# A change to a kernel

A Trainium2 kernel in raw Bass. Each change is traced through the code before it is run; then its result is given, and at the end why.

## The inputs

From the reference program:

~~~python
kernel_name = 'mk_sandwich_d1_jaxref_r8_d1d55c'
~~~

The reference program's inputs, by name, type and shape:

~~~text
L0_attn_x: float32 [4, 1024, 128]
L0_attn_W_dq: float32 [128, 32]
L0_attn_W_uq: float32 [32, 128]
L0_attn_W_dkv: float32 [128, 32]
L0_attn_W_uk: float32 [32, 128]
L0_attn_W_uv: float32 [32, 128]
L0_attn_W_o: float32 [128, 128]
L0_ffn_wqkv: float32 [2, 128, 1536]
L0_ffn_q_scale: float32 [2, 64]
L0_ffn_k_scale: float32 [2, 64]
L0_ffn_wo: float32 [2, 512, 128]
L0_ffn_ln_g: float32 [2, 128]
L0_ffn_ln_b: float32 [2, 128]
L0_ffn_w1: float32 [2, 128, 682]
L0_ffn_b1: float32 [2, 682]
L0_ffn_w2: float32 [2, 341, 128]
L0_ffn_b2: float32 [2, 128]
~~~

## The kernel

This version passes the check below. Parts that the changes do not touch are left out, as marked.

~~~python
from contextlib import ExitStack
import numpy as np
import concourse.bass as bass
from concourse import mybir
F32 = mybir.dt.float32
BF16 = mybir.dt.bfloat16
ALU = mybir.AluOpType
ACT = mybir.ActivationFunctionType
AX = mybir.AxisListType
B, S, D = 4, 1024, 128
P = 128
NT = B * S // P
TB = S // P
NCH = NT // 4
NH, DK, DC = 16, 8, 32
HG = 4
NG = NH // HG
NPAIR = 9
ROWS = NPAIR * DK
KROWS = 96
NM = 3 * HG
VA = DK + 1
VPAD = 32 - VA
SCALE0 = float(1.0 / np.sqrt(np.float32(DK)))
NEG = -1e30
EPS = 1e-5
DEPTH, HEADS, DH, WIN = 2, 8, 64, 64
INNER = HEADS * DH
QK_SCALE = 8.0
KEYS = 3 * WIN
HID = int(D * 4 * 2 / 3)
HC = 114
HCS = [HC, HC, HID - 2 * HC]
def ge(eng, sem, count):
    if isinstance(count, int) and count <= 0:
        return
    eng.wait_ge(sem, count)
def carry_wait(dve, sb):
    dve.memset(sb["spare"], 0.0)
GROUP_LOADS = 4
# ... lines 41 to 48 left out
def project(nc, io, sb):
    with ExitStack() as ctx:
        def tile(name, shape, dt=F32):
            return ctx.enter_context(nc.sbuf_tensor(name, shape, dt))
        def sem(name):
            return ctx.enter_context(nc.semaphore(name))
# ... lines 55 to 64 left out
        psT = ctx.enter_context(nc.psum_tensor("p_psT", [P, 2, 512], F32))
        psC = ctx.enter_context(nc.psum_tensor("p_psC", [P, 2, 512], F32))
        psQK = ctx.enter_context(nc.psum_tensor("p_psQK", [P, 2, 512], F32))
        psV = ctx.enter_context(nc.psum_tensor("p_psV", [P, 512], F32))
# ... lines 69 to 79 left out
        def _(sp):
            sp.dma_start(sb["x"][:, 0:4, :], x_v[:, 0:4, :]).then_inc(x_first, 16)
            sp.dma_start(sb["x"][:, 4:NT, :], x_v[:, 4:NT, :]).then_inc(x_rest, 16)
            sp.dma_start(sb["ks"][ROWS:KROWS, :, :, :], io["c_sel"]).then_inc(sb["const_in"], 16)
            for dst, src in ((sb["ident_b"], io["c_ident_b"]), (sb["mask_q"], io["c_mask_q"]), (sb["mask_k"], io["c_mask_k"])):
                sp.dma_start(dst, src).then_inc(sb["const_in"], 16)
            def send(pair, par):
                c = pair * 2 + par
                sp.wait_ge(parts_done, 2 * c + 2)
                cols = slice(512 * par, 512 * par + 512)
                for a in range(3):
                    sp.dma_start(io["q_parts"][pair, :, a, :, :, cols].rearrange("g d j n -> g (d j) n"),
                                 parts[:, par, 0, a, :]).then_inc(parts_out[par], 16)
                    sp.dma_start(io["k_parts"][pair, :, :, a, :, cols].rearrange("g d j n -> (g d) j n"),
                                 parts[:, par, 1, a, :]).then_inc(parts_out[par], 16)
            send(0, 0)
            send(0, 1)
            for par in range(2):
                sp.wait_ge(parts_out[par], 16 * 6)
            sp.wait_ge(v_copied, 2)
            load_group(sp, io, sb, 0, 0)
            with sp.Fori(1, NCH // 2) as pair:
                for par in range(2):
                    send(pair, par)
        @block.scalar
        def _(act):
            loads = [(sb["ident"], io["c_ident"]), (sb["w_down"][:, 0:DC], io["W_dq"]), (sb["w_down"][:, DC:2 * DC], io["W_dkv"]),
                     (w_given[0:DC, :], io["W_uq"]), (w_given[DC:2 * DC, :], io["W_uk"]),
                     (sb["w_ukv"][DC:2 * DC, D:2 * D], io["W_uv"])]
            for dst, src in loads:
                act.dma_start(dst, src).then_inc(w_in, 16)
            def copy_xnT(c, par):
                act.wait_ge(xnT_done, c + 1)
                ge(act, c_done, c - 1)
                act.activation(xnT[:, par, :], psT[:, par, :], ACT.Copy).then_inc(xnT_copied, 1)
            def copy_c(c, par):
                act.wait_ge(c_done, c + 1)
                ge(act, v_done, c - 1)
                act.activation(cT[:, par, :], psC[0:2 * DC, par, :], ACT.Copy).then_inc(c_copied, 1)
            def copy_v(c, par):
                act.wait_ge(v_done, c + 1)
                for g in range(NG):
                    src = psV[:, :].rearrange("p (t g j d) -> p g t j d", t=4, g=NG, j=HG)[:, g]
                    dst = sb["v_all"][:, g, bass.ts(c, 4), :].rearrange("p t (j a) -> p t j a", a=VA)[:, :, :, 0:DK]
                    i = act.activation(dst, src, ACT.Copy)
                i.then_inc(v_copied, 1)
            copy_xnT(0, 0)
            copy_c(0, 0)
            def step(c, par):
                copy_xnT(c + 1, 1 - par)
                if isinstance(c, int) and c == 0:
                    act.wait_ge(ones_set, 3)
                copy_v(c, par)
                copy_c(c + 1, 1 - par)
            step(0, 0)
            step(1, 1)
            with act.Fori(1, NCH // 2 - 1) as pair:
                for par in range(2):
                    step(pair * 2 + par, par)
            step(NCH - 2, 0)
            copy_v(NCH - 1, 1)
        @block.gpsimd
        def _(pool):
            pool.memset(sb["mhalf"], -0.5).then_inc(ones_set, 1)
            pool.memset(sb["eps"], EPS).then_inc(ones_set, 1)
            def powers(c, par):
                pool.wait_ge(mean_done, c + 1)
                ge(pool, xn_done, c - 1)
                pool.tensor_tensor(ve[:, par, :], mv[:, par, :, 1], sb["eps"][:, 0:4], ALU.add).then_inc(var_done, 1)
                pool.wait_ge(var_done, c + 1)
                pool.tensor_tensor(rstd[:, par, :], ve[:, par, :], sb["mhalf"][:, 0:4], ALU.pow).then_inc(rstd_done, 1)
            pool.wait_ge(ones_set, 2)
            powers(0, 0)
            powers(1, 1)
            with pool.Fori(1, NCH // 2) as pair:
                for par in range(2):
                    powers(pair * 2 + par, par)
        @block.vector
        def _(dve):
            def mean(c, par):
                for t in range(4):
                    i = dve.bn_stats(stats[:, par, t, :], sb["x"][:, c * 4 + t, :])
                i.then_inc(stats_done, 1)
                dve.wait_ge(stats_done, c + 1)
                ge(dve, xn_done, c - 1)
                ge(dve, rstd_done, c - 1)
                carry_wait(dve, sb)
                for t in range(4):
                    i = dve.bn_aggr(mv[:, par, t, :], stats[:, par, t, :])
                i.then_inc(mean_done, 1)
            def norm(c, par):
                dve.wait_ge(rstd_done, c + 1)
                ge(dve, xnT_done, c - 1)
                for t in range(4):
                    i = dve.tensor_scalar(xn[:, par, t, :], sb["x"][:, c * 4 + t, :], mv[:, par, t, 0:1],
                                          rstd[:, par, t:t + 1], ALU.subtract, ALU.mult)
                i.then_inc(xn_done, 1)
            def cut(c, par, w):
                if w == 0 and (not isinstance(c, int) or c >= 2):
                    dve.wait_ge(parts_out[par], (c - par) * (8 * 6))
                dve.wait_ge(qk_done, 2 * c + w + 1)
                dve.tensor_copy(parts[:, par, w, 0, :], psQK[:, w, :]).then_inc(hi_done, 1)
                dve.wait_ge(hi_done, 2 * c + w + 1)
                dve.tensor_tensor(rem[:, par, w, :], psQK[:, w, :], parts[:, par, w, 0, :], ALU.subtract).then_inc(rem1_done, 1)
                dve.wait_ge(rem1_done, 2 * c + w + 1)
                dve.tensor_copy(parts[:, par, w, 1, :], rem[:, par, w, :]).then_inc(mid_done, 1)
                dve.wait_ge(mid_done, 2 * c + w + 1)
                dve.tensor_tensor(parts[:, par, w, 2, :], rem[:, par, w, :], parts[:, par, w, 1, :], ALU.subtract).then_inc(parts_done, 1)
            dve.wait_ge(x_first, 16)
            mean(0, 0)
            norm(0, 0)
            dve.wait_ge(w_in, 16 * 6)
            for rows, dst in ((slice(0, DC), sb["w_uq"][0:DC, :]), (slice(DC, 2 * DC), sb["w_ukv"][DC:2 * DC, 0:D])):
                dve.tensor_copy(dst.rearrange("p (g d j) -> p g d j", g=NG, j=HG),
                                w_given[rows, :].rearrange("p (g j d) -> p g d j", g=NG, j=HG)).then_inc(w_turned, 1)
            dve.memset(sb["v_all"][:, :, :, :], 1.0).then_inc(ones_set, 1)
            dve.wait_ge(x_rest, 16)
            mean(1, 1)
            norm(1, 1)
            mean(2, 0)
            def step(c, par):
                cut(c, par, 0)
                if not isinstance(c, int) or c + 2 < NCH:
                    norm(c + 2, par)
                if not isinstance(c, int) or c + 3 < NCH:
                    mean(c + 3, 1 - par)
                cut(c, par, 1)
            step(0, 0)
            step(1, 1)
            with dve.Fori(1, NCH // 2 - 2) as pair:
                for par in range(2):
                    step(pair * 2 + par, par)
            for c in range(NCH - 4, NCH):
                step(c, c % 2)
        @block.tensor
        def _(pe):
            pe.wait_ge(w_in, 16 * 6)
            pe.wait_ge(w_turned, 2)
            def transposes(c, par):
                pe.wait_ge(xn_done, c + 1)
                ge(pe, xnT_copied, c - 1)
                for t in range(4):
                    i = pe.transpose(psT[:, par, t * P:(t + 1) * P], xn[:, par, t, :], sb["ident"])
                i.then_inc(xnT_done, 1)
            def latents(c, par):
                pe.wait_ge(xnT_copied, c + 1)
                ge(pe, c_copied, c - 1)
                pe.matmul(psC[0:2 * DC, par, :], sb["w_down"], xnT[:, par, :], start=True, stop=True).then_inc(c_done, 1)
            def heads(c, par):
                pe.wait_ge(c_copied, c + 1)
                ge(pe, rem1_done, 2 * c - 1)
                pe.matmul(psQK[:, 0, :], sb["w_uq"][0:DC, :], cT[0:DC, par, :], start=True, stop=True).then_inc(qk_done, 1)
                ge(pe, rem1_done, 2 * c)
                pe.matmul(psQK[:, 1, :], sb["w_ukv"][DC:2 * DC, 0:D], cT[DC:2 * DC, par, :], start=True, stop=True).then_inc(qk_done, 1)
                ge(pe, v_copied, c)
                for t in range(4):
                    i = pe.matmul(psV[:, t * P:(t + 1) * P], cT[DC:2 * DC, par, t * P:(t + 1) * P],
                                  sb["w_ukv"][DC:2 * DC, D:2 * D], start=True, stop=True)
                i.then_inc(v_done, 1)
            transposes(0, 0)
            latents(0, 0)
            def step(c, par):
                transposes(c + 1, 1 - par)
                heads(c, par)
                latents(c + 1, 1 - par)
            step(0, 0)
            step(1, 1)
            with pe.Fori(1, NCH // 2 - 1) as pair:
                for par in range(2):
                    step(pair * 2 + par, par)
            step(NCH - 2, 0)
            heads(NCH - 1, 1)
MAX_UNITS = [(i, j, kc) for i in range(TB) for j in range(HG) for kc in range(i // 4 + 1)]
EXP_GROUPS = [(qc, kt) for qc in range(2) for kt in range(4 * qc + 4)]
NMU, NEG_ = len(MAX_UNITS), len(EXP_GROUPS)
NEU = NEG_ * HG
NM_A = sum(1 for i, _, _ in MAX_UNITS if i < 4)
assert NMU == NEU
def attend(nc, io, sb):
    with ExitStack() as ctx:
        def tile(name, shape, dt=F32):
            return ctx.enter_context(nc.sbuf_tensor(name, shape, dt))
        def sem(name):
            return ctx.enter_context(nc.semaphore(name))
# ... lines 264 to 273 left out
        psM = ctx.enter_context(nc.psum_tensor("a_psM", [P, 3, 512], F32))
        psE = ctx.enter_context(nc.psum_tensor("a_psE", [P, 3, 512], F32))
        psO = ctx.enter_context(nc.psum_tensor("a_psO", [P, 2, 512], F32))
# ... lines 277 to 283 left out
        C_MAX, C_EXP, C_AV, C_O, C_T, C_R = 3, 3, 3, 2, 2, 2
        block = ctx.enter_context(nc.Block())
        NSTAGE = B * NG
        @block.sync
        def _(sp):
            def send_maxima(s, g, half):
                sp.wait_ge(nm_copied, 2 * s + half + 1)
                cols = slice(512 * half, 512 * half + 512)
                sp.dma_start(qs[ROWS:ROWS + NM, g, :, cols], nmT[:, cols].unsqueeze(1).broadcast_to((NM, HG, 512))).then_inc(nm_in[half], 16)
            for g in range(1, NG):
                load_group(sp, io, sb, 0, g)
            for par in range(2):
                sp.wait_ge(sb["parts_out"][par], 16 * 6 * (NCH // 2))
            send_maxima(0, 0, 0)
            with sp.Fori(0, B - 1) as b:
                for g in range(NG):
                    e = b * NG + g
                    send_maxima(e, g, 1)
                    send_maxima(e + 1, (g + 1) % NG, 0)
                    sp.wait_ge(av_done, e * NEG_ + NEG_ + C_AV)
                    load_group(sp, io, sb, b + 1, g)
            for g in range(NG):
                e = (B - 1) * NG + g
                send_maxima(e, g, 1)
                if g < NG - 1:
                    send_maxima(e + 1, g + 1, 0)
            for half in range(2):
                sp.wait_ge(nm_in[half], 16 * NSTAGE)
        @block.gpsimd
        def _(pool):
            for g in range(NG):
                pool.memset(vs[g][:, TB * HG * VA:], 0.0).then_inc(pad_set, 1)
# ... lines 316 to 409 left out
        def _(act):
            def exps(e, n):
                qc, kt = EXP_GROUPS[n]
                w = 512 * (qc + 1) - max(512 * qc, kt * P)
                act.wait_ge(av_done, e * NEG_ + (n + 1))
                for j in range(HG):
                    u = n * HG + j
                    act.wait_ge(score_ready, e * NEU + (u + 1))
                    act.activation(prob[n % 3][:, j, 0:w], psE[:, u % 3, 0:w], ACT.Exp, scale=SCALE0).then_inc(exp_done, 1)
            def copy_maxima(s, half):
                act.wait_ge(nm_T, 2 * s + half + 1)
                if not isinstance(s, int) or s > 0:
                    act.wait_ge(nm_in[half], 16 * s)
                cols = slice(512 * half, 512 * half + 512)
                act.activation(nmT[:, cols], psOb[0:NM, half, 0:512], ACT.Copy).then_inc(nm_copied, 1)
            def copy_outputs(e, qc):
                act.wait_ge(av_done, e * NEG_ + (4 if qc == 0 else NEG_) + C_AV)
                act.wait_ge(o_T, 2 * e + qc - 1 + C_T)
                act.activation(oT[:, qc, :], psO[:, qc, :], ACT.Copy).then_inc(o_copied, 1)
            def slot(e, first, more):
                for n in range(NEG_):
                    exps(e, n)
                    if n == 0 and not first:
                        copy_outputs(e - 1, 1)
                    if n == 1:
                        copy_maxima(e, 1)
                    if n == 4:
                        copy_outputs(e, 0)
                    if n == 6 and more:
                        copy_maxima(e + 1, 0)
            copy_maxima(0, 0)
            slot(0, True, True)
            with act.Fori(0, B - 1) as b:
                for k in range(1, NG + 1):
                    slot(b * NG + k, False, True)
            for g in range(1, NG):
                slot((B - 1) * NG + g, False, g < NG - 1)
            copy_outputs(NSTAGE - 1, 1)
        @block.vector
        def _(dve):
            dve.memset(spare[:, 0:1], 0.0).then_inc(max_read, C_MAX)
            dve.memset(spare[:, 1:2], 0.0).then_inc(exp_done, C_EXP)
            dve.memset(spare[:, 2:3], 0.0).then_inc(av_done, C_AV)
            dve.memset(spare[:, 3:4], 0.0).then_inc(o_copied, C_O)
            dve.memset(spare[:, 4:5], 0.0).then_inc(o_T, C_T)
            dve.memset(spare[:, 5:6], 0.0).then_inc(o_read, C_R)
            def maximum(s, u):
                i, j, kc = MAX_UNITS[u]
                n = min(512, (i + 1) * P - 512 * kc)
                dve.wait_ge(max_ready, s * NMU + (u + 1))
                dve.tensor_reduce(mx[:, 0, i, j, kc:kc + 1], psM[:, u % 3, 0:n], AX.X, ALU.max).then_inc(max_read, 1)
            def cut_maxima(s, half, k):
                step = s * 8 + 4 * half
                tiles = slice(4 * half, 4 * half + 4)
                part = [nmp[:, tiles, :, a].rearrange("p i j -> p (i j)") for a in range(3)]
                if k == 0:
                    upto = NM_A if half == 0 else NMU
                    dve.wait_ge(max_read, s * NMU + upto + C_MAX)
                    dve.tensor_reduce(nm[:, half, :], mx[:, 0, tiles, :, 0:half + 1].rearrange("p i j k -> p (i j) k"), AX.X, ALU.max, negate=True).then_inc(nm_step, 1)
                    return
                dve.wait_ge(nm_step, step + k)
                if k == 1:
                    ge(dve, nm_T, 2 * s + half - 1)
                    dve.tensor_copy(part[0], nm[:, half, :]).then_inc(nm_step, 1)
                if k == 2:
                    dve.tensor_tensor(nmr[:, half, :], nm[:, half, :], part[0], ALU.subtract).then_inc(nm_step, 1)
                if k == 3:
                    dve.tensor_copy(part[1], nmr[:, half, :]).then_inc(nm_step, 1)
                if k == 4:
                    dve.tensor_tensor(part[2], nmr[:, half, :], part[1], ALU.subtract).then_inc(nm_parts, 1)
            def outputs(b, e, g, qc):
                ps = psO[:, qc, :].rearrange("p (t j c) -> p t j c", t=4, j=HG)
                dve.wait_ge(o_T, 2 * e + qc + 1 + C_T)
                dve.reciprocal(rec[:, qc, :, :], ps[:, :, :, DK]).then_inc(rec_done, 1)
                dve.wait_ge(rec_done, 2 * e + qc + 1)
                out = sb["o_tok"][:, bass.ts(b * 2 + qc, 4), g * HG * DK:(g + 1) * HG * DK].rearrange("p t (j d) -> p t j d", d=DK)
                dve.tensor_tensor(out, ps[:, :, :, 0:DK], rec[:, qc, :, :].unsqueeze(3).broadcast_to((P, 4, HG, DK)), ALU.mult).then_inc(o_read, 1)
            def slot(b, e, g, first, more):
                for u in range(NMU):
                    if more:
                        maximum(e + 1, u)
                    if u < 5:
                        cut_maxima(e, 1, u)
                    if u == 14 and not first:
                        outputs(b if g else b - 1, e - 1, (g - 1) % NG, 1)
                    if NM_A <= u < NM_A + 5 and more:
                        cut_maxima(e + 1, 0, u - NM_A)
                    if u == 30:
                        outputs(b, e, g, 0)
            for u in range(NMU):
                maximum(0, u)
                if NM_A <= u < NM_A + 5:
                    cut_maxima(0, 0, u - NM_A)
            slot(0, 0, 0, True, True)
            with dve.Fori(0, B - 1) as b:
                for k in range(1, NG + 1):
                    slot(b + k // NG, b * NG + k, k % NG, False, True)
            for g in range(1, NG):
                slot(B - 1, (B - 1) * NG + g, g, False, g < NG - 1)
            outputs(B - 1, NSTAGE - 1, NG - 1, 1)
def pipelined(eng, n, ring, steps):
    deepest = max(lag for lag, _ in steps)
    first = -(-(deepest + ring) // ring) * ring
    last = n // ring * ring
    def slot(s, place, whole):
        for lag, fn in steps:
            if whole or 0 <= s - lag < n:
                fn(s - lag, (place - lag) % ring)
    first = min(first, last)
    for s in range(first):
        slot(s, s % ring, False)
    if first < last:
        with eng.Fori(first // ring, last // ring) as k:
            for r in range(ring):
                slot(k * ring + r, r, True)
    for s in range(last, n + deepest):
        slot(s, s % ring, False)
def at_least(eng, sem, base, t, k):
    if isinstance(t, int) and t + k <= 0:
        return
    eng.wait_ge(sem, base + t + k)
WINDOW_LOADS = 16 * (4 + 4 * DEPTH)
def load_window_weights(sp, io, sb):
    loads = [(sb["cos"], io["c_cos"]), (sb["sin"], io["c_sin"]), (sb["mask_w"], io["c_mask_w"]), (sb["carry"], io["c_carry"])]
    for l in range(DEPTH):
        loads += [(sb["wqkv"][:, l * 3 * INNER:(l + 1) * 3 * INNER], io["wqkv"][l]),
                  (sb["wo"][:, l * 4 * D:(l + 1) * 4 * D].rearrange("p (c n) -> p c n", n=D), io["wo"][l].rearrange("(c p) n -> p c n", p=P))]
        loads += [(sb["scales"][:, l, w, :], io[name][l:l + 1, :].broadcast_to((P, DH))) for w, name in ((0, "q_scale"), (1, "k_scale"))]
    for dst, src in loads:
        sp.dma_start(dst, src).then_inc(sb["w_in"], 16)
def load_mlp_weights(nc, sp, io, sb, layer):
    w_in, w2, b1 = sb["f_in"], sb["w2"], sb["b1"]
    sp.dma_start(sb["w1"], io["w1"][layer]).then_inc(w_in, 16)
    w2_l = io["w2"][layer]
    sp.dma_start(w2[:, 0:2, :], w2_l[0:2 * HC, :].rearrange("(c p) n -> p c n", p=HC)).then_inc(w_in, 16)
    sp.dma_start(w2[0:HCS[2], 2, :], w2_l[2 * HC:HID, :]).then_inc(w_in, 16)
    b1_l = io["b1"][layer].rearrange("(w n) -> w n", w=2)
    with nc.allow_non_contiguous_dma("a bias to a partition each"):
        for w in range(2):
            for c in range(3):
                sp.dma_start(b1[0:HCS[c], w, c:c + 1], b1_l[w, c * HC:c * HC + HCS[c]].unsqueeze(1)).then_inc(w_in, 16)
        sp.dma_start(sb["lg"], io["ln_g"][layer].unsqueeze(1)).then_inc(w_in, 16)
        sp.dma_start(sb["lb"], io["ln_b"][layer].unsqueeze(1)).then_inc(w_in, 16)
    sp.dma_start(sb["b2"], io["b2"][bass.ds(layer, 1), :].broadcast_to((P, D))).then_inc(w_in, 16)
    sp.dma_start(sb["shift"], io["c_shift"]).then_inc(w_in, 16)
    sp.dma_start(sb["carry_m"], io["c_carry_m"]).then_inc(w_in, 16)
def mix(nc, io, sb):
    with ExitStack() as ctx:
        def tile(name, shape, dt=F32):
            return ctx.enter_context(nc.sbuf_tensor(name, shape, dt))
        def sem(name):
            return ctx.enter_context(nc.semaphore("m_" + name))
        oc = tile("m_oc", [P, 2, 4, P])
        ocT = tile("m_ocT", [P, 2, 4, P])
        stats = tile("m_stats", [P, 2, 2, 4, 6])
        mv = tile("m_mv", [P, 2, 2, 4, 2])
        ve = tile("m_ve", [P, 2, 2, 4])
        rstd = tile("m_rstd", [P, 2, 2, 4])
        shift = tile("m_shift", [P, 2, 2, 4])
        an = tile("m_an", [P, 2, 4, D])
        psT = ctx.enter_context(nc.psum_tensor("m_psT", [P, 2, 512], F32))
        psA = ctx.enter_context(nc.psum_tensor("m_psA", [P, 4, 512], F32))
        w_in, o_staged, oT_done, oT_copied, a_done = sem("w_in"), sem("o_staged"), sem("oT_done"), sem("oT_copied"), sem("a_done")
        stats_done = [sem("stats_a"), sem("stats_x")]
        mean_done = [sem("mean_a"), sem("mean_x")]
        var_done = [sem("var_a"), sem("var_x")]
        rstd_done = [sem("rstd_a"), sem("rstd_x")]
        shift_done = [sem("shift_a"), sem("shift_x")]
        an_done, x1_done, xf_done = sem("an_done"), sem("x1_done"), sem("xf_done")
        block = ctx.enter_context(nc.Block())
        @block.sync
        def _(sp):
            sp.dma_start(sb["w_o"], io["W_o"]).then_inc(w_in, 16)
            load_window_weights(sp, io, sb)
        @block.tensor
        def _(pe):
            pe.wait_ge(w_in, 16)
            def turn(c, r):
                at_least(pe, o_staged, 0, c, 1)
                at_least(pe, oT_copied, 0, c, -1)
                p = r % 2
                for t in range(4):
                    i = pe.transpose(psT[:, p, t * P:(t + 1) * P], oc[:, p, t, :], sb["ident"])
                i.then_inc(oT_done, 1)
            def project_out(c, r):
                at_least(pe, oT_copied, 0, c, 1)
                at_least(pe, an_done, 0, c, -3)
                for t in range(4):
                    i = pe.matmul(psA[:, r, t * P:(t + 1) * P], ocT[:, r % 2, t, :], sb["w_o"], start=True, stop=True)
                i.then_inc(a_done, 1)
            pipelined(pe, NCH, 4, [(0, turn), (0, project_out)])
        @block.scalar
        def _(act):
            def copy(c, r):
                at_least(act, oT_done, 0, c, 1)
                at_least(act, a_done, 0, c, -1)
                act.activation(ocT[:, r % 2, :, :].rearrange("p t c -> p (t c)"), psT[:, r % 2, :], ACT.Copy).then_inc(oT_copied, 1)
            def stage(c, r):
                at_least(act, oT_done, 0, c, -1)
                act.activation(oc[:, r % 2, :, :], sb["o_tok"][:, bass.ts(c, 4), :], ACT.Copy).then_inc(o_staged, 1)
            def normal(w, c, p, outs, ins, done):
                at_least(act, shift_done[w], 0, c, 1)
                for t in range(4):
                    i = act.activation(outs(t), ins(t), ACT.Identity, scale=rstd[:, w, p, t:t + 1], bias=shift[:, w, p, t:t + 1])
                i.then_inc(done, 1)
            def normal_a(c, r):
                at_least(act, x1_done, 0, c, -1)
                normal(0, c, r % 2, lambda t: an[:, r % 2, t, :], lambda t: psA[:, r, t * P:(t + 1) * P], an_done)
            def layers_input(c, r):
                normal(1, c, r % 2, lambda t: sb["xf"][:, c * 4 + t, :], lambda t: sb["x"][:, c * 4 + t, :], xf_done)
            pipelined(act, NCH, 4, [(0, stage), (0, copy), (2, normal_a), (3, layers_input)])
        @block.gpsimd
        def _(pool):
            def powers(w):
                def fn(c, r):
                    p = r % 2
                    at_least(pool, mean_done[w], 0, c, 1)
                    pool.tensor_tensor(ve[:, w, p, :], mv[:, w, p, :, 1], sb["eps"][:, 0:4], ALU.add).then_inc(var_done[w], 1)
                    at_least(pool, var_done[w], 0, c, 1)
                    pool.tensor_tensor(rstd[:, w, p, :], ve[:, w, p, :], sb["mhalf"][:, 0:4], ALU.pow).then_inc(rstd_done[w], 1)
                return fn
            pipelined(pool, NCH, 4, [(0, powers(0)), (1, powers(1))])
        @block.vector
        def _(dve):
            def shifts(w, c, p):
                at_least(dve, rstd_done[w], 0, c, 1)
                dve.scalar_tensor_tensor(out=shift[:, w, p, :], in0=mv[:, w, p, :, 0], scalar=-1.0, in1=rstd[:, w, p, :],
                                         op0=ALU.mult, op1=ALU.mult).then_inc(shift_done[w], 1)
            def moments(w, c, p, source):
                for t in range(4):
                    i = dve.bn_stats(stats[:, w, p, t, :], source(t))
                i.then_inc(stats_done[w], 1)
                at_least(dve, stats_done[w], 0, c, 1)
                carry_wait(dve, sb)
                for t in range(4):
                    i = dve.bn_aggr(mv[:, w, p, t, :], stats[:, w, p, t, :])
                i.then_inc(mean_done[w], 1)
            def moments_a(c, r):
                at_least(dve, a_done, 0, c, 1)
                moments(0, c, r % 2, lambda t: psA[:, r, t * P:(t + 1) * P])
            def shifts_a(c, r):
                shifts(0, c, r % 2)
            def shifts_x(c, r):
                shifts(1, c, r % 2)
            def residual(c, r):
                p = r % 2
                at_least(dve, an_done, 0, c, 1)
                x = sb["x"][:, bass.ts(c, 4), :]
                dve.tensor_tensor(x, x, an[:, p, :, :], ALU.add).then_inc(x1_done, 1)
                at_least(dve, x1_done, 0, c, 1)
                moments(1, c, p, lambda t: sb["x"][:, c * 4 + t, :])
            pipelined(dve, NCH, 4, [(0, moments_a), (2, residual), (1, shifts_a), (3, shifts_x)])
def window(nc, io, sb, layer):
    base = layer * NT
    with ExitStack() as ctx:
        def tile(name, shape, dt=F32):
            return ctx.enter_context(nc.sbuf_tensor(name, shape, dt))
        def sem(name):
            return ctx.enter_context(nc.semaphore("w_" + name))
        wqkv, wo = sb["wqkv"], sb["wo"]
        cos, sin = tile("w_cos", [P, TB, 2, DH]), tile("w_sin", [P, TB, 2, DH])
        xc = tile("w_xc", [P, 2, D])
        hT = tile("w_hT", [P, 2, P + 1])
        sq = tile("w_sq", [P, 2 * INNER])
        ss, ssm, rn = tile("w_ss", [P, 2, 16]), tile("w_ssm", [P, 2, 16]), tile("w_rn", [P, 2, 16])
        raw = tile("w_raw", [P, 2, 2 * INNER])
        t1, t2 = tile("w_t1", [P, 2 * INNER]), tile("w_t2", [P, 2 * INNER])
        rot = tile("w_rot", [P, 2, 2 * INNER])
        qT, kT = tile("w_qT", [P, 2, 4, P]), tile("w_kT", [P, 2, 4, KEYS])
        v = [tile(f"w_v{r}", [P, INNER]) for r in range(4)]
        vb = [tile(f"w_vb{r}", [P, INNER]) for r in range(4)]
        nmx, bias = tile("w_nmx", [P, 2, HEADS]), tile("w_bias", [P, 2, HEADS])
        den, rden = tile("w_den", [P, 2, HEADS]), tile("w_rden", [P, 2, HEADS])
        prob = tile("w_prob", [P, 2, 2, 4, P])
        pT = tile("w_pT", [P, 2, 4, P])
        oT = tile("w_oT", [P, 4, P])
        psQK = ctx.enter_context(nc.psum_tensor("w_psQK", [P, 2, 512], F32))
        psV = ctx.enter_context(nc.psum_tensor("w_psV", [P, 512], F32))
        psT = ctx.enter_context(nc.psum_tensor("w_psT", [P, 2, 512], F32))
        psS = ctx.enter_context(nc.psum_tensor("w_psS", [P, 2, 512], F32))
        psO = ctx.enter_context(nc.psum_tensor("w_psO", [P, 512], F32))
        w_in, tables, zeroed = sb["w_in"], sem("tables"), sem("zeroed")
        xc_in = [sem("xc_in0"), sem("xc_in1")]
        vb_in = [sem(f"vb_in{r}") for r in range(4)]
        xT_done, hT_copied, carried = sem("xT_done"), sem("hT_copied"), sem("carried")
        qk_done, v_done, sq_done, ss_done, ssm_done, rn_done = (sem(x) for x in ("qk_done", "v_done", "sq_done", "ss_done", "ssm_done", "rn_done"))
        v_copied, raw_done, t1_done, t2_done, rot_done, unit_done = (sem(x) for x in ("v_copied", "raw_done", "t1_done", "t2_done", "rot_done", "unit_done"))
        qkT_done, qT_copied, kT_copied, prev_copied = sem("qkT_done"), sem("qT_copied"), sem("kT_copied"), sem("prev_copied")
        s_done, max_done, bias_done, exp_done = sem("s_done"), sem("max_done"), sem("bias_done"), sem("exp_done")
        rden_done, prob_done = sem("rden_done"), sem("prob_done")
        pT_done, pT_copied = [sem("pT_done0"), sem("pT_done1")], [sem("pT_copied0"), sem("pT_copied1")]
        av_done, oT_copied, y_done, xf_done = sem("av_done"), sem("oT_copied"), sem("y_done"), sem("xf_done")
        block = ctx.enter_context(nc.Block())
        def halves(eng, s, t, k):
            if isinstance(t, int) and 2 * t + k <= 0:
                return
            eng.wait_ge(s, base * 2 + t * 2 + k)
        def slots(eng, slot):
            for s in range(8):
                slot(s, s % 4, False)
            with eng.Fori(2, NT // 4 - 1) as k:
                for r in range(4):
                    slot(k * 4 + r, r, True)
            for s in range(NT - 4, NT + 4):
                slot(s, s % 4, False)
        @block.sync
        def _(sp):
            def load_x(t, r):
                at_least(sp, xT_done, base, t, -1)
                sp.dma_start(xc[:, r % 2, :], sb["xf"][:, t, :]).then_inc(xc_in[r % 2], 16)
            def spread_v(t, r):
                at_least(sp, v_copied, base, t, 1)
                halves(sp, av_done, t, -4)
                sp.dma_start(vb[r][0:WIN, :], v[r][0:WIN, :]).then_inc(vb_in[r], 16)
                sp.dma_start(vb[(r + 1) % 4][WIN:P, :], v[r][WIN:P, :]).then_inc(vb_in[r], 16)
            sp.wait_ge(zeroed, layer * 3 + 3)
            for t in range(2):
                load_x(t, t)
            load_mlp_weights(nc, sp, io, sb, layer)
            pipelined(sp, NT, 4, [(0, lambda t, r: None if isinstance(t, int) and t < 2 else load_x(t, r)), (2, spread_v)])
        @block.tensor
        def _(pe):
            def turn_x(t, r):
                p = r % 2
                pe.wait_ge(xc_in[p], (base + t - p) * 8 + 16)
                at_least(pe, pT_copied[0], base, t, -4)
                at_least(pe, hT_copied, base, t, 0)
                pe.transpose(psT[:, 0, 0:P], xc[:, p, :], sb["ident"]).then_inc(xT_done, 1)
            def project_qk(t, r, w):
                if w == 0:
                    at_least(pe, hT_copied, base, t, 1)
                    at_least(pe, carried, base, t, 1)
                    at_least(pe, raw_done, base, t, 0)
                pe.matmul(psQK[:, w, :], hT[:, r % 2, 0:P], wqkv[:, bass.ds(layer * (3 * INNER) + w * INNER, INNER)], start=True, stop=True).then_inc(qk_done, 1)
            def project_v(t, r):
                at_least(pe, v_copied, base, t, 0)
                pe.matmul(psV[:, :], hT[:, r % 2, 0:P], wqkv[:, bass.ds(layer * (3 * INNER) + 2 * INNER, INNER)], start=True, stop=True).then_inc(v_done, 1)
            def turn_qk(t, r):
                at_least(pe, unit_done, base, t, 1)
                at_least(pe, hT_copied, base, t, 4 if not isinstance(t, int) else min(4, NT - t))
                at_least(pe, pT_copied[1], base, t, -1)
                for w in range(2):
                    for c in range(4):
                        i = pe.transpose(psT[:, w, c * P:(c + 1) * P], rot[:, r % 2, w * INNER + c * P:w * INNER + (c + 1) * P], sb["ident"])
                i.then_inc(qkT_done, 1)
            def scores(t, r, w):
                p = r % 2
                if w == 0:
                    at_least(pe, qT_copied, base, t, 1)
                    at_least(pe, kT_copied, base, t, 1)
                    at_least(pe, prev_copied, base, t, 1)
                halves(pe, exp_done, t, w - 1)
                pe.matmul(psS[:, w, :].rearrange("p (c k) -> p c k", c=4), sb["ident_b"],
                          sb["mask_w"][:, t % TB, :].unsqueeze(1).broadcast_to((P, 4, P)), start=True, stop=False, skip_group_check=True)
                rows = slice(DH * w, DH * w + DH)
                for c in range(4):
                    cols = slice(c * P, (c + 1) * P)
                    lower = kT[rows, p, c, :].rearrange("p (a k) -> p a k", a=3)[:, 0:3:2, :]
                    pe.matmul(psS[0:WIN, w, cols].rearrange("p (a k) -> p a k", a=2), qT[rows, p, c, 0:WIN], lower,
                              start=False, stop=True, skip_group_check=True)
                    i = pe.matmul(psS[WIN:P, w, cols], qT[rows, p, c, WIN:P], kT[rows, p, c, 0:P], start=False, stop=True, skip_group_check=True)
                i.then_inc(s_done, 1)
            def turn_p(t, r, b):
                p = r % 2
                if b == 0:
                    at_least(pe, prob_done, base, t, 1)
                    for copied in (qT_copied, kT_copied):
                        at_least(pe, copied, base, t, 1 if isinstance(t, int) and t == NT - 1 else 2)
                for i4 in range(4):
                    i = pe.transpose(psT[:, b, i4 * P:(i4 + 1) * P], prob[:, p, i4 % 2, 2 * b + i4 // 2, :], sb["ident"])
                i.then_inc(pT_done[b], 1)
            def values(t, r, b):
                at_least(pe, pT_copied[b], base, t, 1)
                if b == 0:
                    at_least(pe, xf_done, base, t, 0)
                    pe.wait_ge(vb_in[r], (base + t - r) * 8 + 32)
                    if not isinstance(t, int) or t > 0:
                        rb = (r - 1) % 4
                        pe.wait_ge(vb_in[rb], (base + t - 1 - rb) * 8 + 32)
                for u, src in ((0, vb[r]), (1, v[r])):
                    for i4 in range(4):
                        h = 4 * b + i4
                        c, w = h // 2, h % 2
                        i = pe.matmul(psO[DH * w:DH * w + DH, c * P + WIN * u:c * P + WIN * (u + 1)], src[:, h * DH:(h + 1) * DH],
                                      pT[:, b, i4, WIN * u:WIN * (u + 1)], start=True, stop=True, skip_group_check=True)
                i.then_inc(av_done, 1)
            def out(t, r):
                at_least(pe, oT_copied, base, t, 1)
                for c in range(4):
                    i = pe.matmul(psO[:, 0:P], oT[:, c, :], wo[:, bass.ds(layer * (4 * D) + c * D, D)], start=(c == 0), stop=(c == 3), skip_group_check=True)
                i.then_inc(y_done, 1)
            def slot(s, r, whole):
                def runs(t):
                    return whole or 0 <= t < NT
                r2, r3 = (r - 2) % 4, (r - 3) % 4
                if runs(s):
                    project_qk(s, r, 0)
                    project_qk(s, r, 1)
                if runs(s - 2):
                    turn_qk(s - 2, r2)
                if runs(s - 4):
                    out(s - 4, r)
                if runs(s):
                    project_v(s, r)
                if runs(s - 2):
                    scores(s - 2, r2, 0)
                if runs(s - 3):
                    turn_p(s - 3, r3, 0)
                    turn_p(s - 3, r3, 1)
                if runs(s - 2):
                    scores(s - 2, r2, 1)
                if runs(s - 3):
                    values(s - 3, r3, 0)
                if runs(s + 2):
                    turn_x(s + 2, (r + 2) % 4)
                if runs(s - 3):
                    values(s - 3, r3, 1)
            pe.wait_ge(w_in, WINDOW_LOADS)
            turn_x(0, 0)
            turn_x(1, 1)
            slots(pe, slot)
        @block.scalar
        def _(act):
            def copy_hT(t, r):
                p = r % 2
                at_least(act, xT_done, base, t, 1)
                at_least(act, v_done, base, t, -1)
# ... lines 837 to 844 left out
            def squares(t, r):
                at_least(act, raw_done, base, t, 1)
                at_least(act, ss_done, base, t, 0)
                act.activation(sq[:, :], raw[:, r % 2, :], ACT.Square).then_inc(sq_done, 1)
# ... lines 849 to 854 left out
            def copy_qT(t, r):
                at_least(act, qkT_done, base, t, 1)
                act.activation(qT[:, r % 2, :, :], psT[:, 0, :].rearrange("p (c n) -> p c n", c=4), ACT.Copy).then_inc(qT_copied, 1)
# ... lines 858 to 865 left out
            def copy_pT(t, r):
                at_least(act, pT_done[0], base, t, 1)
                halves(act, av_done, t, -1)
                act.activation(pT[:, 0, :, :], psT[:, 0, :].rearrange("p (b n) -> p b n", b=4), ACT.Copy).then_inc(pT_copied[0], 1)
            def copy_oT(t, r):
                halves(act, av_done, t, 2)
                at_least(act, y_done, base, t, 0)
                act.activation(oT[:, :, :], psO[:, :].rearrange("p (c n) -> p c n", c=4), ACT.Copy).then_inc(oT_copied, 1)
            def slot(s, r, whole):
                def runs(t):
                    return whole or 0 <= t < NT
# ... lines 877 to 899 left out
        def _(pool):
            def rotate(t, r):
                at_least(pool, raw_done, base, t, 1)
                at_least(pool, rot_done, base, t, 0)
                out, src = (x.rearrange("p (w h u d) -> p w h u d", w=2, h=HEADS, u=2) for x in (t2[:, :], raw[:, r % 2, :]))
                for half in range(2):
                    for w in range(2):
                        tab = sin[:, t % TB, w, half * 32:half * 32 + 32].unsqueeze(1).broadcast_to((P, HEADS, 32))
                        i = pool.tensor_tensor(out[:, w, :, half, :], src[:, w, :, 1 - half, :], tab, ALU.mult)
                i.then_inc(t2_done, 1)
                at_least(pool, t1_done, base, t, 1)
                at_least(pool, t2_done, base, t, 1)
                at_least(pool, qkT_done, base, t, -1)
                pool.tensor_tensor(rot[:, r % 2, :], t1[:, :], t2[:, :], ALU.add).then_inc(rot_done, 1)
            def norms(t, r):
                p = r % 2
                at_least(pool, ssm_done, base, t, 1)
                at_least(pool, unit_done, base, t, -1)
                pool.tensor_tensor(rn[:, p, :], ssm[:, p, :], sb["mhalf"][:, 0:16], ALU.pow).then_inc(rn_done, 1)
            pool.wait_ge(tables, layer * 6 + 6)
            pipelined(pool, NT, 4, [(0, rotate), (0, norms)])
        @block.vector
        def _(dve):
# ... lines 923 to 984 left out
            def residual(t, r):
                at_least(dve, y_done, base, t, 1)
                dve.tensor_tensor(sb["xf"][:, t, :], sb["xf"][:, t, :], psO[:, 0:P], ALU.add).then_inc(xf_done, 1)
            def slot(s, r, whole):
                def runs(t):
                    return whole or 0 <= t < NT
# ... lines 991 to 1014 left out
def mlp(nc, io, sb, layer):
    base = layer * NCH
    with ExitStack() as ctx:
        def tile(name, shape, dt=F32):
            return ctx.enter_context(nc.sbuf_tensor(name, shape, dt))
        def sem(name):
            return ctx.enter_context(nc.semaphore("f_" + name))
# ... lines 1022 to 1025 left out
        gate, act_t = tile("f_gate", [HC, 3, 512]), tile("f_act", [HC, 2, 3, 512])
        last = tile("f_last", [P, NCH + 1, WIN])
        psH = ctx.enter_context(nc.psum_tensor("f_psH", [P, 2, 512], F32))
        psT = ctx.enter_context(nc.psum_tensor("f_psT", [P, 512], F32))
        psU = ctx.enter_context(nc.psum_tensor("f_psU", [P, 3, 512], F32))
        psY = ctx.enter_context(nc.psum_tensor("f_psY", [P, 2, 512], F32))
        w_in, last_set = sb["f_in"], sem("last_set")
        shifted, stats_done, mean_done, var_done, rstd_done = (sem(x) for x in ("shifted", "stats_done", "mean_done", "var_done", "rstd_done"))
        hn_done, hnT_done, hT_done, u_done, gate_done, act_done = (sem(x) for x in ("hn_done", "hnT_done", "hT_done", "u_done", "gate_done", "act_done"))
        y_done, y_added, xf_done = sem("y_done"), sem("y_added"), sem("xf_done")
        block = ctx.enter_context(nc.Block())
        def units(eng, s, c, k, per=3):
            if isinstance(c, int) and per * c + k <= 0:
                return
            eng.wait_ge(s, base * per + c * per + k)
        LOADS = 16 * 14
        @block.tensor
        def _(pe):
            def shift_half(c, r):
                p = r % 2
                at_least(pe, hn_done, base, c, -1)
                out = psH[:, p, 0:4 * WIN].rearrange("p (t d) -> p t d", t=4)
                pe.matmul(out, shift[:, :], sb["xf"][:, bass.ts(c, 4), WIN:D], start=True, stop=False, skip_group_check=True)
                pe.matmul(out[:, 0, :], carry[:, :], last[:, c, :], start=False, stop=False, skip_group_check=True)
                pe.matmul(out[:, 1:4, :], carry[:, :], sb["xf"][:, bass.ds(c * 4, 3), WIN:D], start=False, stop=True, skip_group_check=True).then_inc(shifted, 1)
            def turn(c, r):
                at_least(pe, hn_done, base, c, 1)
                at_least(pe, hT_done, base, c, 0)
                for t in range(4):
                    i = pe.transpose(psT[:, t * P:(t + 1) * P], hn[:, r % 2, t, :], sb["ident"])
                i.then_inc(hnT_done, 1)
            def up(c, r):
                at_least(pe, hT_done, base, c, 1)
                n = 0
                for m in range(3):
                    for w in (1, 0):
                        units(pe, gate_done if (n - 3) % 2 == 0 else act_done, c, (n - 3) // 2 + 1)
                        M = HCS[m]
                        pe.matmul(psU[0:M, n % 3, :], w1[:, w * HID + m * HC:w * HID + m * HC + M], hT[:, r % 2, :],
                                  start=True, stop=True).then_inc(u_done, 1)
                        n += 1
            def down(c, r):
                p = r % 2
                units(pe, act_done, c, 3)
                at_least(pe, y_added, base, c, -1)
                for t in range(4):
                    for m in range(3):
                        M = HCS[m]
                        i = pe.matmul(psY[:, p, t * P:(t + 1) * P], act_t[0:M, p, m, t * P:(t + 1) * P], w2[0:M, m, :],
                                      start=(m == 0), stop=(m == 2))
                i.then_inc(y_done, 1)
            pe.wait_ge(w_in, (layer + 1) * LOADS)
            pe.wait_ge(last_set, (layer + 1) * 3)
            pipelined(pe, NCH, 2, [(0, shift_half), (3, down), (1, turn), (2, up)])
        @block.gpsimd
        def _(pool):
            def powers(c, r):
                p = r % 2
                at_least(pool, mean_done, base, c, 1)
                pool.tensor_tensor(ve[:, p, :], mv[:, p, :, 1], sb["eps"][:, 0:4], ALU.add).then_inc(var_done, 1)
                at_least(pool, var_done, base, c, 1)
                pool.tensor_tensor(rstd[:, p, :], ve[:, p, :], sb["mhalf"][:, 0:4], ALU.pow).then_inc(rstd_done, 1)
            pipelined(pool, NCH, 2, [(0, powers)])
        @block.scalar
        def _(act):
            act.wait_ge(w_in, (layer + 1) * LOADS)
            def affine(c, r):
                at_least(act, hnT_done, base, c, 1)
                units(act, u_done, c, -6, 6)
                act.activation(hT[:, r % 2, :], psT[:, :], ACT.Identity, scale=lg[:, 0:1], bias=lb[:, 0:1]).then_inc(hT_done, 1)
            def gelu(c, r):
                for m in range(3):
                    M = HCS[m]
                    units(act, u_done, c, 2 * m + 1, 6)
                    units(act, act_done, c, m - 2)
                    act.activation(gate[0:M, m, :], psU[0:M, (2 * m) % 3, :], ACT.Gelu, bias=b1[0:M, 1, m:m + 1]).then_inc(gate_done, 1)
            pipelined(act, NCH, 2, [(1, affine), (2, gelu)])
        @block.vector
        def _(dve):
            def statistics(c, r):
                p = r % 2
                at_least(dve, shifted, base, c, 1)
                for t in range(4):
                    dve.bn_stats(stats[:, p, t, 0, :], sb["xf"][:, c * 4 + t, 0:WIN])
                    i = dve.bn_stats(stats[:, p, t, 1, :], psH[:, p, t * WIN:(t + 1) * WIN])
                i.then_inc(stats_done, 1)
                at_least(dve, stats_done, base, c, 1)
                carry_wait(dve, sb)
                for t in range(4):
                    i = dve.bn_aggr(mv[:, p, t, :], stats[:, p, t, :, :].rearrange("p a b -> p (a b)"))
                i.then_inc(mean_done, 1)
            def norm(c, r):
                p = r % 2
                at_least(dve, rstd_done, base, c, 1)
                at_least(dve, hnT_done, base, c, -1)
                for t in range(4):
                    dve.tensor_scalar(hn[:, p, t, 0:WIN], sb["xf"][:, c * 4 + t, 0:WIN], mv[:, p, t, 0:1], rstd[:, p, t:t + 1], ALU.subtract, ALU.mult)
                    i = dve.tensor_scalar(hn[:, p, t, WIN:D], psH[:, p, t * WIN:(t + 1) * WIN], mv[:, p, t, 0:1], rstd[:, p, t:t + 1], ALU.subtract, ALU.mult)
                i.then_inc(hn_done, 1)
            def gated(c, r):
                p = r % 2
                for m in range(3):
                    M = HCS[m]
                    units(dve, u_done, c, 2 * m + 2, 6)
                    units(dve, gate_done, c, m + 1)
                    if m == 0:
                        at_least(dve, y_done, base, c, -1)
                    dve.scalar_tensor_tensor(out=act_t[0:M, p, m, :], in0=psU[0:M, (2 * m + 1) % 3, :], scalar=b1[0:M, 0, m:m + 1],
                                             in1=gate[0:M, m, :], op0=ALU.add, op1=ALU.mult).then_inc(act_done, 1)
            def residual(c, r):
                xs = sb["xf"][:, bass.ts(c, 4), :]
                at_least(dve, y_done, base, c, 1)
                dve.tensor_tensor(xs, xs, psY[:, r % 2, :].rearrange("p (t n) -> p t n", t=4), ALU.add).then_inc(y_added, 1)
                at_least(dve, y_added, base, c, 1)
                dve.tensor_tensor(xs, xs, b2[:, :].unsqueeze(1).broadcast_to((P, 4, D)), ALU.add).then_inc(xf_done, 1)
            dve.memset(last[:, :, :], 0.0).then_inc(last_set, 1)
            dve.wait_ge(last_set, layer * 3 + 1)
            src = sb["xf"].rearrange("p (b u t) n -> p b u t n", b=B, u=2)[:, :, 0, 3, WIN:D]
            dst = last[:, 0:NCH, :].rearrange("p (b u) n -> p b u n", u=2)[:, :, 1, :]
            dve.tensor_copy(dst, src).then_inc(last_set, 2)
            dve.wait_ge(w_in, (layer + 1) * LOADS)
            pipelined(dve, NCH, 2, [(3, residual), (0, statistics), (2, gated), (0, norm)])
def last_norm(nc, io, sb):
    with ExitStack() as ctx:
        def tile(name, shape, dt=F32):
            return ctx.enter_context(nc.sbuf_tensor(name, shape, dt))
        def sem(name):
            return ctx.enter_context(nc.semaphore("l_" + name))
# ... lines 1154 to 1161 left out
        def _(sp):
            with sp.Fori(0, NCH // 2) as pair:
                for p in range(2):
                    c = pair * 2 + p
                    sp.wait_ge(y_done, c + 1)
                    sp.dma_start(out_v[:, bass.ts(c, 4), :], y[:, p, :, :]).then_inc(y_out[p], 16)
            for p in range(2):
                sp.wait_ge(y_out[p], 16 * (NCH // 2))
        @block.gpsimd
        def _(pool):
            def powers(c, r):
                p = r % 2
                at_least(pool, mean_done, 0, c, 1)
                pool.tensor_tensor(ve[:, p, :], mv[:, p, :, 1], sb["eps"][:, 0:4], ALU.add).then_inc(var_done, 1)
                at_least(pool, var_done, 0, c, 1)
                pool.tensor_tensor(rstd[:, p, :], ve[:, p, :], sb["mhalf"][:, 0:4], ALU.pow).then_inc(rstd_done, 1)
            pipelined(pool, NCH, 2, [(0, powers)])
        @block.vector
        def _(dve):
            def moments(c, r):
                p = r % 2
                for t in range(4):
                    i = dve.bn_stats(stats[:, p, t, :], sb["xf"][:, c * 4 + t, :])
                i.then_inc(stats_done, 1)
                at_least(dve, stats_done, 0, c, 1)
                carry_wait(dve, sb)
                for t in range(4):
                    i = dve.bn_aggr(mv[:, p, t, :], stats[:, p, t, :])
                i.then_inc(mean_done, 1)
            def finish(c, r):
                p = r % 2
                at_least(dve, rstd_done, 0, c, 1)
                for t in range(4):
                    i = dve.tensor_scalar(yn[:, p, t, :], sb["xf"][:, c * 4 + t, :], mv[:, p, t, 0:1], rstd[:, p, t:t + 1], ALU.subtract, ALU.mult)
                i.then_inc(yn_done, 1)
                at_least(dve, yn_done, 0, c, 1)
                if not isinstance(c, int) or c >= 2:
                    dve.wait_ge(y_out[p], (c - p) * 8)
                dve.tensor_tensor(y[:, p, :, :], yn[:, p, :, :], sb["x"][:, bass.ts(c, 4), :], ALU.add).then_inc(y_done, 1)
            pipelined(dve, NCH, 2, [(0, moments), (1, finish)])
def latent_attention_and_window_layers(nc, io):
    io["q_parts"] = nc.dram_tensor("q_parts", (B, NG, 3, DK, HG, S), BF16).ap()
    io["k_parts"] = nc.dram_tensor("k_parts", (B, NG, DK, 3, HG, S), BF16).ap()
    with ExitStack() as ctx:
        def tile(name, shape, dt=F32):
            return ctx.enter_context(nc.sbuf_tensor(name, shape, dt))
# ... lines 1208 to 1219 left out
        with ExitStack() as first:
            def early(name, shape, dt=F32):
                return first.enter_context(nc.sbuf_tensor(name, shape, dt))[:]
# ... lines 1223 to 1231 left out
            sb["const_in"] = ctx.enter_context(nc.semaphore("const_in"))
            sb["parts"] = early("p_parts", [P, 2, 2, 3, 512], BF16)
            sb["parts_out"] = [ctx.enter_context(nc.semaphore(f"parts_out{par}")) for par in range(2)]
            sb["stack_in"] = [ctx.enter_context(nc.semaphore(f"stack_in{g}")) for g in range(NG)]
# ... lines 1236 to 1241 left out
        sb["w_in"], sb["f_in"] = ctx.enter_context(nc.semaphore("w_w_in")), ctx.enter_context(nc.semaphore("f_w_in"))
# ... lines 1243 to 1285 left out
_INS = {"x": "L0_attn_x", "W_dq": "L0_attn_W_dq", "W_uq": "L0_attn_W_uq", "W_dkv": "L0_attn_W_dkv",
# ... lines 1287 to 1289 left out
def kernel(**inputs):
# ... lines 1291 to 1296 left out
    for short, a in {**given, **constants()}.items():
        arrays["in_" + short] = a
        io[short] = nc.dram_tensor("in_" + short, a.shape, mybir.dt.from_np(a.dtype), kind="ExternalInput").ap()
    io["out"] = nc.dram_tensor("out_x", (B, S, D), F32, kind="ExternalOutput").ap()
# ... lines 1301 to 1303 left out
~~~

## The check

Each version is built for the chip and then run in the instruction-level simulator with its race detector on. The run must end, and the outputs must be finite and agree with the reference within bounds. A version can fail by a data race, a semaphore race, a deadlock, NaN or inf, wrong values, a read of memory that it has not written, or a refusal by the build. The simulator fills memory that was never written with NaN and refuses most reads of bytes that still belong to an earlier tile. The race detector takes semaphore waits and drains, with what follows from them, as order. Queue order serves between TensorE's matmuls and transposes, except in the row-tile case below; on another engine it does not order a compute instruction's write after an earlier compute instruction's read, whatever the distance. It also counts as data races, when nothing orders them, two engines on one PSUM bank and 32-partition quadrant, reads included; two matmuls from different row tiles of one tiling mode into one bank and quadrant; and two Pool instructions in which different Q7 cores both read or both write the same 16 partitions, the cores being counted from each operand's start partition. A wait on an engine's compute instruction covers its earlier compute instructions. Most reads of SBUF or PSUM bytes last written under another tensor's name are refused, padding included.

## Change 1, to the kernel above

~~~diff
--- before.py
+++ after.py
@@ -628,7 +628,7 @@
                     at_least(pool, var_done[w], 0, c, 1)
                     pool.tensor_tensor(rstd[:, w, p, :], ve[:, w, p, :], sb["mhalf"][:, 0:4], ALU.pow).then_inc(rstd_done[w], 1)
                 return fn
-            pipelined(pool, NCH, 4, [(0, powers(0)), (1, powers(1))])
+            pipelined(pool, NCH, 4, [(0, powers(0)), (2, powers(1))])
         @block.vector
         def _(dve):
             def shifts(w, c, p):
~~~

### Trace

1. The diff has one hunk, in `mix`'s gpsimd block. `powers(1)` moves from lag 1 to lag 2 in the Pool `pipelined` call. It touches the issue slot of the Pool instructions that read `mv[:, 1, p, :, 1]`, write `ve[:, 1, p]` and `rstd[:, 1, p]`, wait on `mean_done[1]` and `var_done[1]`, and increment `var_done[1]` and `rstd_done[1]`. No shape, operand or allocation changes.

2. Trip structure. NT = 32, so NCH = 8, and ring = 4. The old deepest lag 1 gives first = ceil(5/4)*4 = 8. The new deepest lag 2 gives ceil(6/4)*4 = 8. `last` = 8, so no Fori is built: slots 0..7 are unrolled, then slots 8 and 9. In slot s, Pool issues powers0(s) and then powers1(s-2). Parity is (place-2)%4%2, which equals (s-2)%2, so the buffers stay right. All eight chunks of both kinds run, and the semaphore totals are unchanged.

3. Can the later slot deadlock? DVE slot s holds moments_a(s), residual(s-2), shifts_a(s-1), shifts_x(s-3). shifts_x(s-3) needs `rstd_done[1]` >= s-2, which is powers1(s-3) in Pool slot s-1. Before it, Pool needs `mean_done[0]` >= s (moments_a(s-1), DVE slot s-1) and `mean_done[1]` >= s-2 (residual(s-3), DVE slot s-1). Both lie earlier on DVE. Middle trip s=5: powers1(2) in Pool slot 4 needs residual(2) in DVE slot 4. Last trip: shifts_x(7) in DVE slot 10 needs powers1(7) in Pool slot 9, fed by residual(7) in DVE slot 9. shifts_a(s-1) needs powers0(s-1), which is preceded by powers1(s-4), fed in DVE slot s-2. No cycle.

4. Buffers of w=1. powers1(c) overwrites `rstd[:, 1, p]`, read by shifts_x(c-2) and layers_input(c-2). It waits on `mean_done[1]` >= c+1, so on residual(c), which has waited for `an_done` >= c+1. normal_a(c) sits in ACT slot c+2, after layers_input(c-2) in ACT slot c+1. shifts_x(c-2) is in DVE slot c+1, before residual(c) in slot c+2. Covered. For `mv[:, 1, p]`, residual(c+2) in DVE slot c+4 follows shifts_x(c) in slot c+3, which waits `rstd_done[1]` >= c+1 for Pool's read, and the `stats_done[1]` wait in residual(c+2) covers the read in shifts_x(c). Covered.

5. Buffers of w=0. powers0(c) writes `rstd[:, 0, p, :]` with no release wait of its own: only `at_least(pool, mean_done[w], 0, c, 1)` and its own `var_done`. Readers of the previous content are shifts_a(c-2) on DVE and normal_a(c-2) on ACT, through `scale=rstd[:, w, p, t:t + 1]`. shifts_a(c-2) is in DVE slot c-1, ahead of moments_a(c), so `mean_done[0]` >= c+1 covers it. What covers normal_a(c-2)?

6. Old order: Pool slot c-1 ended with powers1(c-2), waiting `mean_done[1]` >= c-1. That increment comes from residual(c-2), after `at_least(dve, an_done, 0, c, 1)`, meaning `an_done` >= c-1. So normal_a(c-2) had finished before Pool reached powers0(c). New order: the last such wait before powers0(c) is in powers1(c-3), which reaches only normal_a(c-3). The needed edge is gone.

7. Does another path supply it? Take c=2, the first trip with reuse. Pool issues powers0(0), powers0(1), powers0(2) with no powers1 before it. powers0(2) waits `mean_done[0]` >= 3, from moments_a(2). On DVE only moments_a(0), moments_a(1) and shifts_a(0) stand ahead; residual(0) comes after moments_a(2). moments_a(2) waits `a_done` >= 3. PE project_out(2) waits `oT_copied` >= 3 and an `an_done` count of 0, which is skipped. ACT slot 2 is stage(2), copy(2), normal_a(0), so the `oT_copied` increment comes before normal_a(0). Nothing on this chain waits for `an_done` >= 1.

8. Therefore Pool's pow into `rstd[:, 0, 0, :]` for chunk 2 and ACT's reads of `rstd[:, 0, 0, t:t + 1]` in normal_a(0) are unordered. At c=5 the same: Pool has reached powers1(2), so normal_a(2), while the reader is normal_a(3); PE's `an_done` >= 2 is weaker still. At c=7 the reader is normal_a(5), and Pool's cover stops at normal_a(4).

9. `ve[:, 0, p]`: the add of chunk c follows Pool's wait on `var_done[0]` >= c, which covers the pow of chunk c-2. `mv[:, 0, p]`: moments_a(c) follows shifts_a(c-2), which waits for that chunk's `rstd_done[0]` for Pool's read, and the `stats_done[0]` wait in moments_a(c) covers the read in shifts_a(c-2). `shift[:, 0, p]`: shifts_a(c) follows residual(c-1), which has `an_done` >= c. All closed. Each semaphore in `mix` still has a single incrementing engine, so no semaphore race shows.

10. Weighing: no deadlock, no bad operand, no unwritten read. One missing edge remains, a write after a read between Pool and ACT on `rstd[:, 0, p]` from chunk 2 on. Timing may keep the values right, but between engines the detector counts only waits and drains, with what follows from them, as order, so a data race is the expected first failure.

Verdict before the run: it fails with a data race (chance of passing: 4 in 100).

### Result

The version failed with a data race.

~~~text
RaceCondition: Single-core race (core 0)
WRITE(m_rstd) without proper synchronization with prior op READ(m_rstd) which is Activation instruction #893, but this WRITE is only synchronized with Activation instructions through #892.
Prior Instruction I-14278 : ACT Activation wait:S[m_shift_a]>=1 out=[dt.float32@m_an_set:[[1024, 128], [1, 128]]] in=[dt.float32@m_psA_set:[[2048, 128], [1, 128]], dt.float32@m_shift_set:[[16, 128], [1, 1]], dt.float32@m_rstd_set:[[16, 128], [1, 1]], 0] func=ActivationFunctionType.Identity 
Current Instruction I-14401 :  PL TensorTensor wait:S[m_var_a]>=3 out=[dt.float32@m_rstd_set:[[16, 128], [1, 4]]] in=[dt.float32@m_ve_set:[[16, 128], [1, 4]], dt.float32@mhalf_set:[[16, 128], [1, 4]]] op=AluOpType.pow  update:S[m_rstd_a]++1
~~~

## Trying a fix

Steps 6 to 8 found it: I-14278, waiting on m_shift_a >= 1, is normal_a(0); I-14401, waiting on m_var_a >= 3, is the pow of powers0(2). Pool's order stops at Activation #892, short of reader #893. Before the pow, powers0(c) needs its own `an_done` >= c-1.

~~~diff
--- before.py
+++ after.py
@@ -625,4 +625,6 @@
                     p = r % 2
                     at_least(pool, mean_done[w], 0, c, 1)
+                    if w == 0:
+                        at_least(pool, an_done, 0, c, -1)
                     pool.tensor_tensor(ve[:, w, p, :], mv[:, w, p, :, 1], sb["eps"][:, 0:4], ALU.add).then_inc(var_done[w], 1)
                     at_least(pool, var_done[w], 0, c, 1)
~~~

The wait puts all four activations of normal_a(c-2) before the pow of chunk c; chunks 0 and 1 skip it. The risk is a cycle: normal_a(c-2) needs shifts_a(c-2), in DVE slot c-1, and layers_input(c-4), whose powers1(c-4) is in Pool slot c-2. Both precede Pool slot c, so none closes. The w=1 buffers stay covered by residual's `an_done` wait, lag 2 is kept and no count changes. A pass is likely. Chance of passing: 95 in 100.

The patched version passed the check.

The run confirms that the added wait closes the reported race without a deadlock; the patched version was not run on a chip. It cures the fault and keeps lag 2. Placed before the add, the wait also holds the add, which writes only `ve`, giving up that add's overlap with `normal_a(c-2)`.

## Why change 1 failed

The rule is the check's own: between engines, only waits, drains and what follows from them give order, so a ring slot is free for a writer on another engine once waits reach every reader of its old content. Before the change, `powers(1)` at lag 1 gave `powers(0)` that wait. A chip is exposed too: the Trainium skill's architecture overview calls unsynchronised access by independent engines a real hazard. Whether the values would change there was not run.

The trace in hindsight. The forecast was right. Steps 6 and 7 decided it: the lost `an_done` edge, and chunk 2 as the first reuse. Step 7 has one false number: "an `an_done` count of 0". For `project_out(2)`, `at_least(pe, an_done, 0, c, -3)` gives 2 - 3 = -1; it is skipped all the same, so the finding stands. The failing run confirms the race at chunk 2. The later pairs of step 8, at c=5 and c=7, follow from the code but no run shows them; in the patched version the same wait covers them.

To carry over. When a stage's lag in a software pipeline changes, list which other stages on that engine relied on its waits to free their ring buffers, and recount the chunk those waits reach before each overwrite.
